# A change to a kernel

A Trainium2 kernel in raw Bass. Each change is traced through the code before it is run; then its result is given, and at the end why.

## The inputs

From the reference program:

~~~python
kernel_name = 'mk_hybrid_d1_jaxref_r8_7b8462'
~~~

The reference program's inputs, by name, type and shape:

~~~text
L0_attn_a_x: float32 [2, 1024, 128]
L0_attn_a_Wq: float32 [128, 1024]
L0_attn_a_Wkv: float32 [128, 128]
L0_attn_a_Wout: float32 [1024, 128]
L0_attn_a_bout: float32 [128]
L0_attn_a_rel_emb: float32 [32, 16]
L0_attn_b_qkv_w: float32 [128, 384]
L0_attn_b_qkv_b: float32 [384]
L0_attn_b_w1_write: float32 [128, 64]
L0_attn_b_w2_write: float32 [128, 64]
L0_attn_b_w1_read: float32 [128, 64]
L0_attn_b_w2_read: float32 [128, 64]
L0_attn_b_kv_geo_w: float32 [128, 256]
L0_attn_b_out_w: float32 [128, 128]
L0_attn_b_out_b: float32 [128]
L0_attn_b_kv_gate: float32 []
L0_attn_b_mem_scale: float32 [16]
L0_attn_b_decay_logits: float32 [16]
L0_ffn_router_w: float32 [128, 8]
L0_ffn_w1: float32 [8, 128, 512]
L0_ffn_b1: float32 [8, 512]
L0_ffn_w2: float32 [8, 512, 128]
L0_ffn_b2: float32 [8, 128]
~~~

## The kernel

This version passes the check below. Parts that the changes do not touch are left out, as marked.

~~~python
import numpy as np
import concourse.bass as bass
from concourse import mybir
from contextlib import ExitStack
F32 = mybir.dt.float32
F32R = mybir.dt.float32r
BF16 = mybir.dt.bfloat16
I32 = mybir.dt.int32
ALU = mybir.AluOpType
ACT = mybir.ActivationFunctionType
AX = mybir.AxisListType
P = 128
BATCH, SEQ, D = 2, 1024, 128
TOK = BATCH * SEQ
TILES = TOK // P
QT = SEQ // P
BANK = 512
BLK = BANK // P
# ... lines 19 to 22 left out
BIAS_W = 2 * P
BIAS_M = P + BIAS_W - 1
B_HEADS, B_DH = 16, 8
GRP = 4
REP = P // (GRP * B_DH)
PAIRS = 21
ROWS = 7 * B_HEADS
# ... lines 30 to 35 stand in the diff
    def __call__(self, ins):
        self.n += 1
        ins.then_inc(self.sem, 1)
        self.eng.wait_ge(self.sem, self.n)
class Phase:
# ... lines 41 to 45 left out
    def sem(self, name):
        sem = self.ctx.enter_context(self.nc.semaphore(f"{self.name}_{name}"))
        self.used.append(sem)
        return sem
    def psum(self, name, shape):
        return self.ctx.enter_context(self.nc.psum_tensor(f"{self.name}_{name}", shape, F32))
    def sb(self, name, shape, dt=F32):
        return self.ctx.enter_context(self.nc.sbuf_tensor(f"{self.name}_{name}", shape, dt))
# ... lines 54 to 57 left out
        for sem in self.used:
            self.nc.sync.sem_clear(sem)
        return out
def layernorm(nc, name, X, xn, xnT, ident, router=None, logit=None, beside=None):
    with Phase(nc, name) as ph:
        stats, mv = ph.sb("stats", [P, TILES, 6]), ph.sb("mv", [P, TILES, 2])
        var, dev, rstd = ph.sb("var", [P, TILES]), ph.sb("dev", [P, TILES]), ph.sb("rstd", [P, TILES])
        bank = [ph.psum(f"bank{i}", [P, BANK]) for i in range(TILES // BLK)]
        chain, var_ready, dev_ready = ph.sem("chain"), ph.sem("var_ready"), ph.sem("dev_ready")
        xn_ready, turned, copied = ph.sem("xn_ready"), ph.sem("turned"), ph.sem("copied")
        block = ph.block()
# ... lines 69 to 71 left out
        def _(dve):
            link = Chain(dve, chain)
            nc.vector.memset(xnT[:, :, 0:1], 0.0)
            for i in range(TILES):
                ins = nc.vector.bn_stats(stats[:, i, :], X[:, i, :])
            link(ins)
            for i in range(TILES):
                ins = nc.vector.bn_aggr(mv[:, i, :], stats[:, i, :])
            link(ins)
            nc.vector.tensor_scalar(var[:, :], mv[:, :, 1], EPS, None, ALU.add).then_inc(var_ready, 1)
# ... lines 82 to 88 stand in the diff
            act.wait_ge(var_ready, 1)
            nc.scalar.activation(dev[:, :], var[:, :], ACT.Sqrt).then_inc(dev_ready, 1)
            for g in range(TILES // BLK):
                act.wait_ge(turned, g + 1)
                b, at = g // (QT // BLK), 1 + (g % (QT // BLK)) * BANK
                nc.scalar.activation(xnT[:, b, at:at + BANK], bank[g][:, :], ACT.Copy).then_inc(copied, 1)
        @block.tensor
        def _(pe):
# ... lines 97 to 103 stand in the diff
                if i % BLK == 0:
                    pe.wait_ge(copied, i // BLK + 1)
                at = 1 + (i % QT) * P
                nc.tensor.matmul(logit[:, i, :], xnT[:, i // QT, at:at + P], router[:, :], start=True, stop=True)
def attention_a(nc, name, xnT, wq, KH, KL, Vd, bias_near, woa, X, ident, loaded, biased, copies, beside):
# ... lines 109 to 112 left out
    RING, SLOTS_S = 3, 3
# ... lines 114 to 147 left out
    slot, kinds = {}, []
# ... lines 149 to 152 left out
    with Phase(nc, name) as ph:
        score = [ph.psum(f"score{i}", [P, 2 * BANK]) for i in range(2)]
        bank = [ph.psum(f"slot{i}", [P, BANK]) for i in range(SLOTS_S)]
# ... lines 156 to 170 left out
        block = ph.block()
# ... lines 172 to 185 left out
        def _(pe):
# ... lines 187 to 215 left out
            def turn(g, i, half):
                dst = open_slot(slot["ab"[half], (g, i)])
                if i == 0:
                    pe.wait_ge(exp_done, (g + 1) * HS)
                for jj in range(BLK):
                    ins = nc.tensor.transpose(dst[:, jj * P:(jj + 1) * P], probs(g)[:, 2 * jj + half, i * P:(i + 1) * P], ident[:, :])
                ins.then_inc(slot_filled, 1)
# ... lines 223 to 271 left out
        def _(dve):
# ... lines 273 to 307 left out
            def add(g):
# ... lines 309 to 409 left out
def attention_b(nc, name, QS4, KS4, V9, O_all, ident, hmask, ones_r, ident_bf, later_bf, cols):
# ... lines 411 to 414 left out
    PER = len(S_STEPS)
# ... lines 416 to 419 left out
    RING, SLOTS_S = 4, 3
# ... lines 421 to 443 left out
    slot = {}
# ... lines 445 to 452 left out
    with Phase(nc, name) as ph:
        st = ph.psum("st", [P, GRP, BANK])
        bank = [ph.psum(f"slot{i}", [P, BANK]) for i in range(SLOTS_S)]
# ... lines 456 to 469 left out
        block = ph.block()
# ... lines 471 to 482 left out
        def _(pe):
# ... lines 484 to 501 left out
            def scores_t(n, pair):
# ... lines 503 to 509 left out
                for a in (2 * pair, 2 * pair + 1):
                    rows = slice(a * 32, (a + 1) * 32)
                    nc.tensor.matmul(st[:, a, lo:], KS4[rows, g, k0:k0 + P], QS4[rows, g, q0:q0 + BANK - lo], start=True, stop=False)
            def shifts_t(n, pair):
# ... lines 514 to 517 left out
                for a in (2 * pair, 2 * pair + 1):
                    rows = slice(a * 32, (a + 1) * 32)
# ... lines 520 to 535 left out
            def turn(u, blocks):
                dst = open_slot(u)
                for j in range(HALF):
                    ins = nc.tensor.transpose(dst[:, j * P:(j + 1) * P], blocks[:, j, :], ident[:, :])
                ins.then_inc(slot_filled, 1)
# ... lines 541 to 621 left out
        def _(act):
# ... lines 623 to 629 left out
            for n in range(0, STEPS + 1):
# ... lines 631 to 633 left out
                if n >= 1 and ends_chunk(n - 1):
                    i = chunks_before[n - 1]
                    act.wait_ge(pv_done, n)
                    if i >= 2:
                        act.wait_ge(slot_filled, slot["out", chunk_ends[i - 2]] + 1)
                    nc.scalar.activation(OT[i % 2][:, :], pv[:, :], ACT.Copy).then_inc(out_ready, 1)
        @block.gpsimd
        def _(pool):
            def query_alone(j):
                b, g = j // QT // NG, j // QT % NG
                at = b * SEQ + j % QT * P
                if j >= RING:
                    last = max(m for m in range((j - RING) // QT * PER, ((j - RING) // QT + 1) * PER) if tile_of(m) == j - RING)
                    pool.wait_ge(slot_filled, slot["s", last, GRP - 1] + 1)
                nc.gpsimd.tensor_tensor(alone[j % RING][:, :, :], QS4[:, g, at:at + P].bitcast(F32).unsqueeze(1).to_broadcast([P, GRP, P]),
                                        hmask.unsqueeze(2).to_broadcast([P, GRP, P]), ALU.mult).then_inc(q_alone, 1)
# ... lines 650 to 662 left out
def project_out(nc, name, O_all, blocks, w_out, bias, X, ident):
    with Phase(nc, name) as ph:
        pt = [ph.psum(f"pt{i}", [P, BANK]) for i in range(4)]
        y_ps = [ph.psum(f"y{i}", [P, BANK]) for i in range(2)]
        oT = [ph.sb(f"oT{i}", [P, blocks, P]) for i in range(2)]
        turned, y_done, y_used = ph.sem("turned"), ph.sem("y_done"), ph.sem("y_used")
        moved_act, biased = ph.sem("moved_act"), ph.sem("biased")
        block = ph.block()
# ... lines 671 to 674 left out
        def _(pe):
            def turn(i):
                for c in range(per):
                    n = i * per + c
                    if n >= 4:
                        pe.wait_ge(moved_act, n - 3)
                    for j in part(c):
                        ins = nc.tensor.transpose(pt[n % 4][:, (j % BLK) * P:(j % BLK + 1) * P],
                                                  O_all[:, i, j * P:(j + 1) * P], ident[:, :])
                    ins.then_inc(turned, 1)
            turn(0)
            for i in range(TILES):
# ... lines 687 to 694 left out
                ins.then_inc(y_done, 1)
        @block.scalar
        def _(act):
            for i in range(TILES):
                if i >= 2:
                    act.wait_ge(y_done, i - 1)
                for c in range(per):
                    act.wait_ge(turned, i * per + c + 1)
                    w = P * len(part(c))
                    nc.scalar.activation(oT[i % 2][:, c * BLK:c * BLK + len(part(c)), :].rearrange("p j q -> p (j q)"),
                                         pt[(i * per + c) % 4][:, 0:w], ACT.Copy).then_inc(moved_act, 1)
        @block.vector
        def _(dve):
            nc.vector.tensor_tensor(X[:, :, :], X[:, :, :], bias[:, :].unsqueeze(1).to_broadcast([P, TILES, D]),
                                    ALU.add).then_inc(biased, 1)
            dve.wait_ge(biased, 1)
            for i in range(TILES):
                dve.wait_ge(y_done, i + 1)
                nc.vector.tensor_tensor(X[:, i, :], X[:, i, :], y_ps[i % 2][:, 0:D], ALU.add).then_inc(y_used, 1)
def prepare_a(nc, xnT, wkv, KH, KL, Vd, beside):
    with Phase(nc, "prep_a") as ph:
# ... lines 716 to 718 left out
        block = ph.block()
        beside(block)
        @block.tensor
        def _(pe):
            for g in range(4):
                b, at = g // 2, 1 + (g % 2) * BANK
                nc.tensor.matmul(kp[g][:, :], wkv[:, 0, :], xnT[:, b, at:at + BANK],
                                 start=True, stop=True).then_inc(k_done, 1)
            for i in range(TILES):
                at = 1 + (i % QT) * P
                ins = nc.tensor.matmul(vp[i // BLK][:, (i % BLK) * P:(i % BLK + 1) * P],
                                       xnT[:, i // QT, at:at + P], wkv[:, 1, :], start=True, stop=True)
                if i % BLK == BLK - 1:
                    ins.then_inc(v_done, 1)
        @block.scalar
        def _(act):
            for g in range(4):
                act.wait_ge(k_done, g + 1)
                nc.scalar.activation(KH[:, g * BANK:(g + 1) * BANK], kp[g][:, :], ACT.Copy).then_inc(high, 1)
            for g in range(4):
                act.wait_ge(v_done, g + 1)
                nc.scalar.activation(Vd[:, g * BLK:(g + 1) * BLK, :].rearrange("p t d -> p (t d)"), vp[g][:, :], ACT.Copy)
        @block.vector
        def _(dve):
            for g in range(4):
# ... lines 744 to 750 stand in the diff
        a, ex, mask = ph.sb("a", [P, TILES, E]), ph.sb("ex", [P, TILES, E]), ph.sb("mask", [P, TILES, E])
        mask_bf = ph.sb("mask_bf", [P, TILES, E], BF16)
        tot, run, one = ph.sb("tot", [P, TILES, E]), ph.sb("run", [P, TILES, E]), ph.sb("one", [P, TILES])
        m1, m2, pos = ph.sb("m1", [P, TILES]), ph.sb("m2", [P, TILES]), ph.sb("pos", [P, TILES])
        keep, row = ph.sb("keep", [P, TILES]), ph.sb("row", [P, TILES])
        chain, shifted, exped = ph.sem("chain"), ph.sem("shifted"), ph.sem("exped")
        masked, counted = ph.sem("masked"), ph.sem("counted")
        block = ph.block()
# ... lines 759 to 761 left out
        def _(pe):
            pe.wait_ge(masked, 1)
            flat = mask_bf[:, :, :].rearrange("p t e -> p (t e)")
            nc.tensor.matmul(count[:, :, :].rearrange("p t e -> p (t e)"), upper[:, :], flat, start=True, stop=True)
            nc.tensor.matmul(total[:, :, :].rearrange("p t e -> p (t e)"), ones_bf[:, :], flat,
                             start=True, stop=True).then_inc(counted, 1)
        @block.scalar
        def _(act):
            act.wait_ge(shifted, 1)
            nc.scalar.activation(ex[:, :, :], a[:, :, :], ACT.Exp).then_inc(exped, 1)
        @block.vector
# ... lines 773 to 778 stand in the diff
            link(nc.vector.tensor_reduce(m2[:, :], ex[:, :, :], AX.X, ALU.add))
            link(nc.vector.tensor_reduce(m1[:, :], ex[:, :, :], AX.X, ALU.max))
            link(nc.vector.reciprocal(keep[:, :], m2[:, :]))
            link(nc.vector.tensor_tensor(gate[:, :], m1[:, :], keep[:, :], ALU.mult))
# ... lines 783 to 796 left out
            link(nc.vector.tensor_tensor(a[:, :, :], mask[:, :, :], ebase[:, :, :], ALU.mult))
            link(nc.vector.tensor_reduce(row[:, :], a[:, :, :], AX.X, ALU.add))
            link(nc.vector.tensor_scalar(keep[:, :], pos[:, :], float(CAP), None, ALU.is_le))
            link(nc.vector.tensor_tensor(row[:, :], row[:, :], pos[:, :], ALU.add))
            link(nc.vector.tensor_tensor(row[:, :], row[:, :], spare[:, :], ALU.subtract))
# ... lines 802 to 963 stand in the diff
    WT = 2 * QT
    with Phase(nc, "geo") as ph:
        G = ph.sb("G", [P, BATCH, 2, QT, 2, 4, H])
        T1, T2 = ph.sb("T1", [P, BATCH, WT, 6, H]), ph.sb("T2", [P, BATCH, WT, 6, H])
        L = ph.sb("L", [P, BATCH, WT, 9, H])
# ... lines 969 to 974 left out
        bank = [ph.psum(f"bank{i}", [P, BANK]) for i in range(7)]
# ... lines 976 to 978 left out
        turned, used, scored = ph.sem("turned"), ph.sem("used"), ph.sem("scored")
        nz, ez, dec_exp = ph.sem("nz"), ph.sem("ez"), ph.sem("dec_exp")
        decay_b = row_decay[0:ROWS, 0:1].to_broadcast([ROWS, BANK])
        block = ph.block()
        LINE = ((0, 1), (0, 2), (0, 3), (2, 3), (1, 3), (1, 2))
        order = [(b, g, w, c) for b in range(BATCH) for g in range(3) for w in range(2) for c in range(2)]
        PER = len(order) // BATCH
        @block.gpsimd
        def _(pool):
            constants()
        @block.tensor
        def _(pe):
# ... lines 991 to 1007 left out
            for n, (b, g, w, c) in enumerate(order):
# ... lines 1009 to 1018 left out
                ins.then_inc(turned, 1)
# ... lines 1020 to 1024 left out
        def _(act):
            nc.scalar.activation(dec_e[0:ROWS, :], decay_logits[0:ROWS, :], ACT.Exp, scale=-1.0).then_inc(dec_exp, 1)
            for i in range(TILES // 2):
                act.wait_ge(g_done, i + 1)
                b, t = i // (QT // 2), 2 * (i % (QT // 2))
                nc.scalar.activation(G[:, b, :, t:t + 2, :, :, :].rearrange("p w t a c h -> p t w (a c h)"),
                                     bank[i % 7][:, :].rearrange("p (t w k) -> p t w k", t=2, w=2), ACT.Copy).then_inc(g_moved, 1)
            for b in range(BATCH):
                act.wait_ge(lines, b + 1)
                nc.scalar.activation(T1[:, b, :, :, :].rearrange("p n c h -> p n (c h)"),
                                     L[:, b, :, 0:6, :].rearrange("p n c h -> p n (c h)"), ACT.Square).then_inc(squared, 1)
            for b in range(BATCH):
                act.wait_ge(nz, b + 1)
                nc.scalar.activation(e1[:, b * QT:(b + 1) * QT, :], z[:, b * QT:(b + 1) * QT, :], ACT.Exp, scale=-1.0).then_inc(ez, 1)
        @block.vector
        def _(dve):
# ... lines 1041 to 1053 left out
            def products(b):
# ... lines 1055 to 1062 left out
                for w in range(2):
                    rows, o = slice(w * QT, (w + 1) * QT), 3 * w
# ... lines 1065 to 1067 left out
                for w in range(2):
                    rows, o, n = slice(w * QT, (w + 1) * QT), 3 * w, 0
# ... lines 1070 to 1076 left out
            def scan(b, g):
                n = (b * 3 + g) * 4
                m = M[g % 2]
                for c in range(2):
                    dve.wait_ge(turned, n + c + 1)
# ... lines 1082 to 1091 left out
            def weigh(b):
                dve.wait_ge(scored, b + 1)
                rows = slice(b * QT, (b + 1) * QT)
                nc.vector.tensor_tensor(z[:, rows, :], s_ps[:, rows, :], scale_row[:, :].unsqueeze(1).to_broadcast([P, QT, H]),
                                        ALU.mult).then_inc(nz, 1)
            def gates(b):
                rows = slice(b * QT, (b + 1) * QT)
# ... lines 1099 to 1120 left out
def prepare_b(nc, xnT, w_kv, kv_bias, w_q, q_bias, gate, QS4, KS4, V9, hi_sign, lo_q, lo_k, ident):
    H = B_HEADS
    NG = H // GRP
    with Phase(nc, "prep_b") as ph:
# ... lines 1125 to 1135 left out
        block = ph.block()
# ... lines 1137 to 1162 left out
        def _(act):
            def high_keys(i):
                act.wait_ge(k_done, i + 1)
                nc.scalar.activation(KS4[:, :, i * P:(i + 1) * P], k_ps[i % 2][:, :].rearrange("p (g t) -> p g t", g=NG),
                                     ACT.Copy, scale=hi_sign[:, 1:2]).then_inc(k_high, 1)
            act.wait_ge(shifted, 1)
            for i in range(TILES):
# ... lines 1170 to 1176 left out
                nc.scalar.activation(QS4[:, g, t * BANK:(t + 1) * BANK], q[i % 4][:, :], ACT.Copy, scale=hi_sign[:, 0:1]).then_inc(q_high, 1)
# ... lines 1178 to 1182 left out
        def _(dve):
            nc.vector.tensor_scalar(q_shift[:, :], q_bias[:, :], -(B_DH ** -0.5), None, ALU.mult).then_inc(shifted, 1)
            def repeat(i):
# ... lines 1186 to 1188 left out
                nc.vector.tensor_copy(rep[i % 2][:, :, :, :, :].rearrange("p g a r d -> p (g a) r d"),
                                      kv[:, i, 0, :, :].unsqueeze(2).to_broadcast([P, H, REP, B_DH])).then_inc(rep_done, 1)
            def low(i):
# ... lines 1192 to 1194 left out
                nc.vector.scalar_tensor_tensor(dst, q[i % 4][:, :], lo_q, dst.bitcast(F32), ALU.mult, ALU.add).then_inc(q_low, 1)
                dve.wait_ge(k_high, i + 1)
                dst = KS4[:, :, i * P:(i + 1) * P]
                nc.vector.scalar_tensor_tensor(dst, k_ps[i % 2][:, :].rearrange("p (g t) -> p g t", g=NG), lo_k,
                                               dst.bitcast(F32), ALU.mult, ALU.add).then_inc(k_free, 1)
            for i in range(TILES):
                dve.wait_ge(kv_done, i + 1)
                nc.vector.tensor_tensor(kv[:, i, :, :, :].rearrange("p a h d -> p (a h d)"), kv_ps[i % 2][:, :],
                                        kv_bias[:, :], ALU.add).then_inc(kv_read, 1)
# ... lines 1204 to 1211 left out
        def _(pool):
            link = Chain(pool, pool_chain)
            nc.gpsimd.memset(V9[:, :, :, B_DH:], 1.0)
            for i in range(TILES):
                pool.wait_ge(kv_read, i + 1)
                for a in range(2):
                    geo = kv[:, i, 2 + a, :, :]
                    ins = nc.gpsimd.tensor_tensor(geo, geo, gate[:, i, :].unsqueeze(2).to_broadcast([P, H, B_DH]), ALU.mult)
                link(ins)
                nc.gpsimd.tensor_tensor(kv[:, i, 0, :, :], kv[:, i, 0, :, :], kv[:, i, 2, :, :], ALU.add).then_inc(keyed, 1)
                nc.gpsimd.tensor_tensor(V9[:, i, :, 0:B_DH], kv[:, i, 1, :, :], kv[:, i, 3, :, :], ALU.add)
# ... lines 1223 to 1228 left out
def tables():
# ... lines 1230 to 1238 left out
    put("prio", np.tile(E - np.arange(E), (P, TILES)))
    put("ebase", np.tile(CAP * np.arange(E), (P, TILES)))
# ... lines 1241 to 1248 left out
    copy = (r // B_DH) % REP
# ... lines 1250 to 1266 left out
    return t
def build(nc, t, out):
    ctx = ExitStack()
    with ctx:
        def sb(name, shape, dt=F32):
# ... lines 1272 to 1278 stand in the diff
        upper_bf, ones_bf = sb("upper_bf", [P, P], BF16), sb("ones_bf", [P, P], BF16)
        wkv = sb("wkv", [P, 2, 2, A_DH])
        woa, bouta = sb("woa", [P, A_HEADS * A_DH // P, D]), sb("bouta", [P, D])
        router, b1T = sb("router", [P, E]), sb("b1T", [P, FB, E])
        w_geo, qkvw, geow = sb("w_geo", [P, 4, 4 * B_HEADS]), sb("qkvw", [P, 3 * D]), sb("geow", [P, 2 * D])
        w_kv, w_q = sb("w_kv", [P, BANK]), sb("w_q", [P, B_HEADS // GRP, P])
        kv_bias, q_bias = sb("kv_bias", [P, BANK]), sb("q_bias", [P, B_HEADS // GRP])
        wob, boutb = sb("wob", [P, 1, D]), sb("boutb", [P, D])
# ... lines 1287 to 1293 stand in the diff
        KH, KL = (attn.enter_context(nc.sbuf_tensor(n, [P, TOK], F32R)) for n in ("KH", "KL"))
        Vd = attn.enter_context(nc.sbuf_tensor("Vd", [P, TILES, P], F32))
        wqa = attn.enter_context(nc.sbuf_tensor("wqa", [P, A_HEADS * A_DH], F32))
        bias_near = attn.enter_context(nc.sbuf_tensor("bias_near", [P, A_HEADS, BANK], F32))
        ph = attn.enter_context(Phase(nc, "setup"))
# ... lines 1299 to 1301 left out
        g_stored, zfill, late, small = (ph.sem(n) for n in ("g_stored", "zfill", "late", "small"))
        tables_ready, biased, cleared = ph.sem("tables_ready"), ph.sem("biased"), ph.sem("cleared")
        expanded = [ph.sem(f"expanded{i}") for i in range(2)]
        first = ExitStack()
        LATE = 10 + 4
        g_ps = first.enter_context(nc.psum_tensor("g", [P, BANK], F32))
        block = first.enter_context(nc.Block())
        @block.sync
        def _(sp):
            sp.dma_start(X[:, :, :], t["x"].rearrange("b (t p) d -> p (b t) d", p=P)).then_inc(loaded, 16)
            sp.dma_start(tab[:, :], t["table"]).then_inc(loaded, 16)
            sp.dma_start(rel[0:BUCKETS, :], t["rel_emb"]).then_inc(loaded, 16)
            for i in range(2):
                sp.dma_start(wkv[:, i, :, :], bass.AP(tensor=t["Wkv"].tensor, offset=i * A_DH, ap=[[2 * A_DH, P], [0, 2], [1, A_DH]])
                             ).then_inc(loaded, 16)
            sp.wait_ge(loaded, 16 * 5)
        @block.tensor
        def _(pe):
            pe.wait_ge(loaded, 16 * 5)
            pe.wait_ge(zeroed, 1)
            lo, hi = COLS["bucket"]
            nc.tensor.matmul(g_ps[0:A_HEADS, 0:BIAS_M], rel[:, :], tab[0:BUCKETS + 1, lo:hi], start=True, stop=True).then_inc(g_done, 1)
        @block.vector
        def _(dve):
# ... lines 1326 to 1334 stand in the diff
            @block.sync
            def _(sp):
                sp.wait_ge(g_ready, 1)
                sp.dma_start(by_dist_dram[:, :], g_sb[:, :]).then_inc(g_stored, 16)
                sp.wait_ge(g_stored, 16)
                sp.dma_start(wqa[:, :], t["Wq"]).then_inc(tables_ready, 16)
                for i in range(2):
                    heads = slice(i * A_HEADS // 2, (i + 1) * A_HEADS // 2)
                    sp.dma_start(bias_dram[:, :].rearrange("(h p) w -> h p w", p=P)[heads],
                                 bass.AP(tensor=by_dist_dram, offset=heads.start * BIAS_M + P - 1,
                                         ap=[[BIAS_M, A_HEADS // 2], [-1, P], [1, BIAS_W]])).then_inc(expanded[i], 16)
        def bias_stored(block):
            @block.sync
            def _(sp):
                for i in range(2):
                    heads = slice(i * A_HEADS // 2, (i + 1) * A_HEADS // 2)
                    sp.wait_ge(expanded[i], 16)
                    sp.dma_start(bias_near[:, heads, BANK - BIAS_W:], bias_dram[:, :].rearrange("(h p) w -> p h w", p=P)[:, heads, :]).then_inc(tables_ready, 16)
# ... lines 1353 to 1359 left out
                ):
                    sp.dma_start(dst, src).then_inc(late, 16)
        def last_loads(block):
            @block.sync
            def _(sp):
                for h in range(ROWS // B_HEADS):
                    sp.dma_start(decay[h * B_HEADS:(h + 1) * B_HEADS, :], t["decay_logits"].rearrange("(h a) -> h a", a=1)).then_inc(small, 16)
                for a in range(GRP):
                    for r in range(REP):
                        sp.dma_start(q_bias[a * 32 + r * B_DH:a * 32 + (r + 1) * B_DH, :],
                                      bass.AP(tensor=t["qkv_b"].tensor, offset=a * B_DH, ap=[[1, B_DH], [GRP * B_DH, B_HEADS // GRP]]), allow_slow_non_contiguous=True
                                      ).then_inc(small, 16)
# ... lines 1372 to 1384 stand in the diff
            nc.gpsimd.tensor_copy(w_kv[:, 0:2 * D], qkvw[:, D:]).then_inc(cleared, 1)
            nc.gpsimd.tensor_copy(w_kv[:, 2 * D:], geow[:, :]).then_inc(cleared, 1)
            nc.gpsimd.tensor_copy(w_q[:, :, :].rearrange("p g (a r d) -> p (g a) r d", a=GRP, r=REP),
                                  qkvw[:, 0:D].rearrange("p (h d) -> p h d", h=B_HEADS).unsqueeze(2).to_broadcast([P, B_HEADS, REP, B_DH])).then_inc(cleared, 1)
            pool.wait_ge(cleared, 4)
            w_lines = geow[:, :].rearrange("p (w a c h) -> p w a c h", w=2, a=2, c=4)
            for i in range(4):
                nc.gpsimd.tensor_copy(w_lines[:, i % 2, i // 2, :, :].rearrange("p c h -> p h c"),
                                      w_geo[:, i, :].rearrange("p (h c) -> p h c", c=4)).then_inc(cleared, 1)
            pool.wait_ge(cleared, 8)
# ... lines 1395 to 1411 stand in the diff
            ones_r = a.enter_context(nc.sbuf_tensor("ones_r", [P, P], F32R))
            ident_bf, later_bf = (a.enter_context(nc.sbuf_tensor(n, [P, P], BF16)) for n in ("ident_bf", "later_bf"))
            cols = [a.enter_context(nc.sbuf_tensor(f"cols{i}", [P, QT, P], F32)) for i in range(2)]
            def constants():
                nc.gpsimd.tensor_copy(ones_r[:, :], col["ones"])
# ... lines 1417 to 1422 left out
            QS4, KS4 = (a.enter_context(nc.sbuf_tensor(n, [P, B_HEADS // GRP, TOK], F32R)) for n in ("QS4", "KS4"))
            V9 = a.enter_context(nc.sbuf_tensor("V9", [P, TILES, B_HEADS, 32], F32))
            O = a.enter_context(nc.sbuf_tensor("Ob", [P, TILES, D], F32))
            lo = COLS["low"][0]
            prepare_b(nc, xnT, w_kv, kv_bias, w_q, q_bias, gate_b, QS4, KS4, V9, col["sign"],
# ... lines 1428 to 1434 stand in the diff
            @block.sync
            def _(sp):
                sp.dma_start(out.rearrange("b (t p) d -> p (b t) d", p=P), X[:, :, :]).then_inc(stored, 16)
                sp.wait_ge(stored, 16)
def kernel(**inputs):
# ... lines 1440 to 1455 left out
~~~

## The check

Each version is built for the chip and then run in the instruction-level simulator with its race detector on. The run must end, and the outputs must be finite and agree with the reference within bounds. A version can fail by a data race, a semaphore race, a deadlock, NaN or inf, wrong values, a read of memory that it has not written, or a refusal by the build. The simulator fills memory that was never written with NaN and refuses most reads of bytes that still belong to an earlier tile. The race detector takes semaphore waits and drains, with what follows from them, as order. Queue order serves between TensorE's matmuls and transposes, except in the row-tile case below; on another engine it does not order a compute instruction's write after an earlier compute instruction's read, whatever the distance. It also counts as data races, when nothing orders them, two engines on one PSUM bank and 32-partition quadrant, reads included; two matmuls from different row tiles of one tiling mode into one bank and quadrant; and two Pool instructions in which different Q7 cores both read or both write the same 16 partitions, the cores being counted from each operand's start partition. A wait on an engine's compute instruction covers its earlier compute instructions. Most reads of SBUF or PSUM bytes last written under another tensor's name are refused, padding included.

## Change 1, to the kernel above

~~~diff
--- before.py
+++ after.py
@@ -30,6 +30,7 @@
 E, F, CAP = 8, 512, TOK // 8
 FB = F // P
 SLOTS = E * CAP
+DW = D + 4
 class Chain:
     def __init__(self, eng, sem):
         self.eng, self.sem, self.n = eng, sem, 0
@@ -82,7 +83,7 @@
             dve.wait_ge(dev_ready, 1)
             link(nc.vector.reciprocal(rstd[:, :], dev[:, :]))
             for i in range(TILES):
-                nc.vector.tensor_scalar(xn[:, i, :], X[:, i, :], mv[:, i, 0:1], rstd[:, i:i + 1],
+                nc.vector.tensor_scalar(xn[:, i, 0:D], X[:, i, :], mv[:, i, 0:1], rstd[:, i:i + 1],
                                         ALU.subtract, ALU.mult).then_inc(xn_ready, 1)
         @block.scalar
         def _(act):
@@ -97,7 +98,7 @@
             for i in range(TILES):
                 pe.wait_ge(xn_ready, i + 1)
                 j = i % BLK
-                ins = nc.tensor.transpose(bank[i // BLK][:, j * P:(j + 1) * P], xn[:, i, :], ident[:, :])
+                ins = nc.tensor.transpose(bank[i // BLK][:, j * P:(j + 1) * P], xn[:, i, 0:D], ident[:, :])
                 if j == BLK - 1:
                     ins.then_inc(turned, 1)
             for i in range(TILES if router is not None else 0):
@@ -744,7 +745,7 @@
                 dve.wait_ge(high, g + 1)
                 nc.vector.tensor_tensor(KL[:, g * BANK:(g + 1) * BANK], kp[g][:, :],
                                         KH[:, g * BANK:(g + 1) * BANK].bitcast(F32), ALU.subtract)
-def route(nc, name, logit, consts, slot, gate):
+def route(nc, name, logit, consts, slot, gate, token):
     upper, ones_bf, prio, ebase, spare = consts
     with Phase(nc, name) as ph:
         count, total = (ph.psum(n, [P, BANK // E, E])[:, 0:TILES, :] for n in ("count", "total"))
@@ -773,6 +774,7 @@
         def _(dve):
             link = Chain(dve, chain)
             nc.vector.memset(one[:, :], 1.0)
+            nc.vector.tensor_scalar(token, spare[:, :], -(SLOTS + 1.0), None, ALU.add)
             link(nc.vector.tensor_reduce(m1[:, :], logit[:, :, :], AX.X, ALU.max))
             nc.vector.tensor_tensor(a[:, :, :], logit[:, :, :], wide(m1), ALU.subtract).then_inc(shifted, 1)
             dve.wait_ge(exped, 1)
@@ -802,162 +804,128 @@
             link(nc.vector.tensor_tensor(row[:, :], row[:, :], keep[:, :], ALU.mult))
             link(nc.vector.tensor_tensor(row[:, :], row[:, :], spare[:, :], ALU.add))
             nc.vector.tensor_scalar(slot[:, :], row[:, :], -1.0, None, ALU.add)
-def experts(nc, name, xn, X, slot, gate, b1T, b2_dram, w1_dram, w2_dram, xe_dram, ye_dram, ident):
+def experts(nc, name, xn, X, slot, gate, b1T, w1, w2, b2, weights, xe_dram, ye_dram, ident):
     with Phase(nc, name) as ph:
-        NW = 2
-        w1 = [ph.sb(f"w1_{i}", [P, F]) for i in range(NW)]
-        w2 = [ph.sb(f"w2_{i}", [P, FB, D]) for i in range(NW)]
-        b2 = [ph.sb(f"b2_{i}", [P, D]) for i in range(NW)]
-        xe = [ph.sb(f"xe{i}", [P, 2, D]) for i in range(NW)]
-        xeT = [ph.sb(f"xeT{i}", [P, CAP]) for i in range(NW)]
-        hT = [ph.sb(f"hT{i}", [P, FB, CAP]) for i in range(NW)]
-        ye = [ph.sb(f"ye{i}", [P, 2, D]) for i in range(NW)]
+        RING = 2
+        xe = ph.sb("xe", [P, SLOTS // P, DW])
+        xeT = [ph.sb(f"xeT{i}", [P, CAP]) for i in range(RING)]
+        hT = [ph.sb(f"hT{i}", [P, FB, CAP]) for i in range(RING)]
+        ye = [ph.sb(f"ye{i}", [P, 2, D]) for i in range(RING)]
         back = ph.sb("back", [P, TILES, D])
-        t_ps = [ph.psum(f"t{i}", [P, BANK])[:, 0:CAP] for i in range(2)]
-        h_ps = [ph.psum(f"h{i}", [P, 2, CAP]) for i in range(4)]
-        y_ps = [ph.psum(f"y{i}", [P, BLK, D])[:, 0:2, :] for i in range(2)]
-        sent = ph.sem("sent")
-        w1_ready, w2_ready = [ph.sem(f"w1_ready{i}") for i in range(NW)], [ph.sem(f"w2_ready{i}") for i in range(NW)]
-        xe_ready = [ph.sem(f"xe_ready{i}") for i in range(NW)]
-        turned, xeT_ready, h_done = ph.sem("turned"), ph.sem("xeT_ready"), ph.sem("h_done")
+        t_ps = [ph.psum(f"t{i}", [P, BANK])[:, 0:CAP] for i in range(RING)]
+        h_ps = [ph.psum(f"h{i}", [P, 2, CAP]) for i in range(2 * RING)]
+        y_ps = [ph.psum(f"y{i}", [P, BLK, D])[:, 0:2, :] for i in range(RING)]
+        sent, turned, xeT_ready, h_done = ph.sem("sent"), ph.sem("turned"), ph.sem("xeT_ready"), ph.sem("h_done")
         relu_act, relu_dve, y_done, ye_ready = ph.sem("relu_act"), ph.sem("relu_dve"), ph.sem("y_done"), ph.sem("ye_ready")
-        stored = [ph.sem(f"stored{i}") for i in range(NW)]
+        xe_ready = [ph.sem(f"xe_ready{e}") for e in range(E)]
+        returned = [ph.sem(f"returned{i}") for i in range(RING)]
         fetched = [ph.sem(f"fetched{i}") for i in range(TILES // BLK)]
         block = ph.block()
-        ITS = E // NW
-        def first_layer(eng, e, i):
-            eng.dma_start(w1[i][:, :], bass.AP(tensor=w1_dram.tensor, offset=e * (D * F), ap=[[F, P], [1, F]])).then_inc(w1_ready[i], 16)
         @block.gpsimd
         def _(pool):
             for i in range(TILES):
                 pool.indirect_dma_start(out=xe_dram[:, :], out_offset=bass.IndirectOffsetOnAxis(ap=slot[:, i:i + 1], axis=0),
                                         in_=xn[:, i, :], in_offset=None).then_inc(sent, 16)
-            def rows(e, i):
-                pool.dma_start(xe[i][:, :, :], bass.AP(tensor=xe_dram, offset=e * (CAP * D),
-                                                       ap=[[D, P], [P * D, 2], [1, D]])).then_inc(xe_ready[i], 16)
-            pool.wait_ge(sent, 16 * TILES)
-            for i in range(NW):
-                rows(i, i)
-            with pool.Fori(0, ITS - 1) as it:
-                for i in range(NW):
-                    pool.wait_ge(turned, it * NW + i + 1)
-                    rows((it + 1) * NW + i, i)
-            for i in range(NW):
-                pool.wait_ge(stored[i], 16 * (ITS + 1))
-            for i in range(TILES):
-                pool.indirect_dma_start(out=back[:, i, :], out_offset=None, in_=ye_dram[:, :],
-                                        in_offset=bass.IndirectOffsetOnAxis(ap=slot[:, i:i + 1], axis=0)).then_inc(fetched[i // BLK], 16)
+            for e in range(E):
+                pool.wait_ge(ye_ready, e + 1)
+                for c in range(2):
+                    token = xe[:, 2 * e + c, D:D + 1].bitcast(I32)
+                    pool.indirect_dma_start(out=ye_dram[:, :], out_offset=bass.IndirectOffsetOnAxis(ap=token, axis=0),
+                                            in_=ye[e % RING][:, c, :], in_offset=None).then_inc(returned[e % RING], 16)
         @block.sync
         def _(sp):
-            def second_layer(e, i):
-                sp.dma_start(w2[i][:, :, :], bass.AP(tensor=w2_dram.tensor, offset=e * (F * D),
-                                                     ap=[[D, P], [P * D, FB], [1, D]])).then_inc(w2_ready[i], 16)
-                sp.dma_start(b2[i][:, :], bass.AP(tensor=b2_dram.tensor, offset=e * D, ap=[[0, P], [1, D]])).then_inc(w2_ready[i], 16)
-            for i in range(NW):
-                first_layer(sp, i, i)
-                second_layer(i, i)
-            def body(it, last):
-                for i in range(NW):
-                    n = it * NW + i
-                    if not last:
-                        sp.wait_ge(ye_ready, n + 2)
-                        second_layer((it + 1) * NW + i, i)
-                    sp.wait_ge(ye_ready, n + 2)
-                    sp.dma_start(bass.AP(tensor=ye_dram, offset=n * (CAP * D),
-                                         ap=[[D, P], [P * D, 2], [1, D]]), ye[i][:, :, :]).then_inc(stored[i], 16)
-            with sp.Fori(0, ITS - 1) as it:
-                body(it, False)
-            body(ITS - 1, True)
+            sp.wait_ge(sent, 16 * TILES)
+            for e in range(E):
+                sp.dma_start(xe[:, 2 * e:2 * e + 2, :], bass.AP(tensor=xe_dram, offset=e * (CAP * DW),
+                                                                ap=[[DW, P], [P * DW, 2], [1, DW]])).then_inc(xe_ready[e], 16)
+            for i in range(RING):
+                sp.wait_ge(returned[i], 32 * (E // RING))
+            for i in range(TILES // BLK):
+                sp.dma_start(back[:, i * BLK:(i + 1) * BLK, :], bass.AP(tensor=ye_dram, offset=i * (BLK * P * D),
+                                                                       ap=[[D, P], [P * D, BLK], [1, D]])).then_inc(fetched[i], 16)
         @block.tensor
         def _(pe):
-            for sem in (xeT_ready, ye_ready):
-                pe.sem_inc(sem, 1)
-            for sem in (relu_act, relu_dve):
-                pe.sem_inc(sem, 2)
-            for sem in stored:
-                pe.sem_inc(sem, 16)
-            def turn(it, i):
-                n = it * NW + i
-                pe.wait_ge(xe_ready[i], (it + 1) * 16)
-                if not (isinstance(it, int) and it == 0):
-                    pe.wait_ge(xeT_ready, n)
+            def turn(e):
+                pe.wait_ge(xe_ready[e], 16)
+                if e >= RING:
+                    pe.wait_ge(xeT_ready, e - RING + 1)
                 for c in range(2):
-                    ins = nc.tensor.transpose(t_ps[i][:, c * P:(c + 1) * P], xe[i][:, c, :], ident[:, :])
+                    ins = nc.tensor.transpose(t_ps[e % RING][:, c * P:(c + 1) * P], xe[:, 2 * e + c, 0:D], ident[:, :])
                 ins.then_inc(turned, 1)
-            def first(it, i):
-                n = it * NW + i
-                pe.wait_ge(xeT_ready, n + 2)
-                pe.wait_ge(w1_ready[i], (it + 1) * 16)
-                pe.wait_ge(relu_act, n + 1)
-                pe.wait_ge(relu_dve, n + 1)
+            def first(e):
+                pe.wait_ge(xeT_ready, e + 1)
+                pe.wait_ge(weights[e], 48)
+                if e >= RING:
+                    pe.wait_ge(relu_act, e - RING + 1)
+                    pe.wait_ge(relu_dve, e - RING + 1)
                 for f in range(FB):
-                    ins = nc.tensor.matmul(h_ps[2 * i + f // 2][:, f % 2, :], w1[i][:, f * P:(f + 1) * P], xeT[i][:, :],
+                    ins = nc.tensor.matmul(h_ps[2 * (e % RING) + f // 2][:, f % 2, :], w1[:, e, f * P:(f + 1) * P], xeT[e % RING][:, :],
                                            start=True, stop=True)
                     if f % 2:
                         ins.then_inc(h_done, 1)
-            def second(it, i):
-                n = it * NW + i
-                pe.wait_ge(relu_act, n + 3)
-                pe.wait_ge(relu_dve, n + 3)
-                pe.wait_ge(w2_ready[i], (it + 1) * 32)
-                pe.wait_ge(ye_ready, n + 1)
+            def second(e):
+                pe.wait_ge(relu_act, e + 1)
+                pe.wait_ge(relu_dve, e + 1)
+                if e >= RING:
+                    pe.wait_ge(ye_ready, e - RING + 1)
                 for c in range(2):
                     for f in range(FB):
-                        ins = nc.tensor.matmul(y_ps[i][:, c, :], hT[i][:, f, c * P:(c + 1) * P], w2[i][:, f, :],
+                        ins = nc.tensor.matmul(y_ps[e % RING][:, c, :], hT[e % RING][:, f, c * P:(c + 1) * P], w2[:, e, f, :],
                                                start=f == 0, stop=f == FB - 1)
                 ins.then_inc(y_done, 1)
-            assert NW == 2
-            turn(0, 0)
-            turn(0, 1)
-            first(0, 0)
-            with pe.Fori(0, ITS - 1) as it:
-                first(it, 1)
-                turn(it + 1, 0)
-                second(it, 0)
-                first(it + 1, 0)
-                turn(it + 1, 1)
-                second(it, 1)
-            first(ITS - 1, 1)
-            second(ITS - 1, 0)
-            second(ITS - 1, 1)
+            turn(0)
+            turn(1)
+            first(0)
+            for e in range(E):
+                if e + 1 < E:
+                    first(e + 1)
+                if e + 2 < E:
+                    turn(e + 2)
+                second(e)
         @block.scalar
         def _(act):
-            def body(it, last):
-                for i in range(NW):
-                    n = it * NW + i
-                    act.wait_ge(turned, n + 1)
-                    nc.scalar.activation(xeT[i][:, :], t_ps[i][:, :], ACT.Copy).then_inc(xeT_ready, 1)
-                    act.wait_ge(h_done, 2 * n + 1)
-                    for f in range(2):
-                        ins = nc.scalar.activation(hT[i][:, f, :], h_ps[2 * (i % 2)][:, f, :], ACT.Relu,
-                                                   bias=b1T[:, f, bass.ds(n, 1)])
-                    ins.then_inc(relu_act, 1)
-                    if not last:
-                        act.wait_ge(h_done, 2 * n + 2)
-                        first_layer(act, (it + 1) * NW + i, i)
-            with act.Fori(0, ITS - 1) as it:
-                body(it, False)
-            body(ITS - 1, True)
+            def copy(e):
+                act.wait_ge(turned, e + 1)
+                if e >= RING:
+                    act.wait_ge(h_done, 2 * (e - RING) + 2)
+                nc.scalar.activation(xeT[e % RING][:, :], t_ps[e % RING][:, :], ACT.Copy).then_inc(xeT_ready, 1)
+            def relu(e):
+                act.wait_ge(h_done, 2 * e + 1)
+                if e >= RING:
+                    act.wait_ge(y_done, e - RING + 1)
+                for f in range(2):
+                    ins = nc.scalar.activation(hT[e % RING][:, f, :], h_ps[2 * (e % RING)][:, f, :], ACT.Relu, bias=b1T[:, f, e:e + 1])
+                ins.then_inc(relu_act, 1)
+            copy(0)
+            copy(1)
+            relu(0)
+            for e in range(E):
+                if e + 1 < E:
+                    relu(e + 1)
+                if e + 2 < E:
+                    copy(e + 2)
         @block.vector
         def _(dve):
-            def body(it):
-                for i in range(NW):
-                    n = it * NW + i
-                    dve.wait_ge(h_done, 2 * n + 2)
-                    for f in range(2, FB):
-                        ins = nc.vector.tensor_scalar(hT[i][:, f, :], h_ps[2 * (i % 2) + 1][:, f % 2, :],
-                                                      b1T[:, f, bass.ds(n, 1)], 0.0, ALU.add, ALU.max)
-                    ins.then_inc(relu_dve, 1)
-                    dve.wait_ge(w2_ready[i], (it + 1) * 32)
-                    dve.wait_ge(y_done, n + 1)
-                    dve.wait_ge(stored[i], (it + 1) * 16)
-                    nc.vector.tensor_tensor(ye[i][:, :, :], y_ps[i][:, :, :],
-                                            b2[i][:, :].unsqueeze(1).to_broadcast([P, 2, D]), ALU.add).then_inc(ye_ready, 1)
-            with dve.Fori(0, ITS) as it:
-                body(it)
+            def relu(e):
+                dve.wait_ge(h_done, 2 * e + 2)
+                if e >= RING:
+                    dve.wait_ge(y_done, e - RING + 1)
+                for f in range(2, FB):
+                    ins = nc.vector.tensor_scalar(hT[e % RING][:, f, :], h_ps[2 * (e % RING) + 1][:, f % 2, :],
+                                                  b1T[:, f, e:e + 1], 0.0, ALU.add, ALU.max)
+                ins.then_inc(relu_dve, 1)
+            relu(0)
+            for e in range(E):
+                if e + 1 < E:
+                    relu(e + 1)
+                dve.wait_ge(y_done, e + 1)
+                if e >= RING:
+                    dve.wait_ge(returned[e % RING], 32 * (e // RING))
+                nc.vector.tensor_tensor(ye[e % RING][:, :, :], y_ps[e % RING][:, :, :],
+                                        b2[:, e, :].unsqueeze(1).to_broadcast([P, 2, D]), ALU.add).then_inc(ye_ready, 1)
             for i in range(TILES):
                 if i % BLK == 0:
-                    dve.wait_ge(fetched[i // BLK], 16 * BLK)
+                    dve.wait_ge(fetched[i // BLK], 16)
                 nc.vector.scalar_tensor_tensor(X[:, i, :], back[:, i, :], gate[:, i:i + 1], X[:, i, :], ALU.mult, ALU.add)
 def geometry(nc, xnT, w_geo, sel, decay_logits, scale_row, kv_gate, gate, ident, constants):
     H = B_HEADS
@@ -1272,7 +1240,7 @@
             return ctx.enter_context(nc.sbuf_tensor(name, shape, dt))
         def dram(name, shape):
             return nc.dram_tensor(name, shape, F32, kind="Internal")
-        X, xn, xnT = sb("X", [P, TILES, D]), sb("xn", [P, TILES, D]), sb("xnT", [P, BATCH, SEQ + 1])
+        X, xn, xnT = sb("X", [P, TILES, D]), sb("xn", [P, TILES, DW]), sb("xnT", [P, BATCH, SEQ + 1])
         tab = sb("tab", [P, TABLE_W])
         col = {k: tab[:, lo:hi] for k, (lo, hi) in COLS.items()}
         ident = col["ident"]
@@ -1287,7 +1255,8 @@
         kv_gate, scale_row, decay = sb("kv_gate", [P, 1]), sb("scale_row", [P, B_HEADS]), sb("decay", [P, 1])
         slot, gate = sb("slot", [P, TILES], I32), sb("gate", [P, TILES])
         bias_dram = dram("bias_by_query_and_key", [A_HEADS * P, BIAS_W])
-        by_dist_dram, xe_dram, ye_dram = dram("bias_by_distance", [B_HEADS, BIAS_M]), dram("to_experts", [SLOTS + TOK, D]), dram("from_experts", [SLOTS + TOK, D])
+        by_dist_dram = dram("bias_by_distance", [B_HEADS, BIAS_M])
+        xe_dram, ye_dram = ([dram(f"{n}{k}", [SLOTS + TOK, w]) for k in range(2)] for n, w in (("to_experts", DW), ("from_experts", D)))
         def row(a, n, offset=0):
             return bass.AP(tensor=a.tensor, offset=offset, ap=[[0, P], [1, n]])
         attn = ExitStack()
@@ -1326,9 +1295,11 @@
             nc.vector.memset(rel[BUCKETS:BUCKETS + 1, :], 1.0).then_inc(zeroed, 1)
             nc.vector.memset(bias_near[:, :, 0:BANK - BIAS_W], 0.0)
             nc.vector.memset(kv_bias[:, 2 * D:], 0.0)
+            nc.vector.memset(xn[:, :, D + 1:], 0.0)
             dve.wait_ge(g_done, 1)
             nc.vector.tensor_copy(g_sb[:, :], g_ps[0:A_HEADS, 0:BIAS_M]).then_inc(g_ready, 1)
             nc.vector.tensor_copy(upper_bf[:, :], col["upper"])
+            nc.vector.tensor_scalar(xn[:, :, D].bitcast(I32), col["spare"], -1.0, None, ALU.add)
             nc.vector.tensor_copy(ones_bf[:, :], col["ones"])
         first.close()
         def fills(block):
@@ -1372,13 +1343,14 @@
                 for f in range(FB):
                     sp.dma_start(b1T[:, f, :], t["b1"][:, f * P:(f + 1) * P].rearrange("e p -> p e"), allow_slow_non_contiguous=True).then_inc(small, 16)
                 sp.wait_ge(cleared, 1)
-                sp.dma_start(bass.AP(tensor=xe_dram, offset=0, ap=[[D, P], [P * D, TILES], [1, D]]), xn[:, :, :]).then_inc(zfill, 16)
-                sp.dma_start(bass.AP(tensor=ye_dram, offset=SLOTS * D, ap=[[D, P], [P * D, TILES], [1, D]]), xn[:, :, :]).then_inc(zfill, 16)
-                sp.wait_ge(zfill, 32)
+                for k in range(2):
+                    sp.dma_start(bass.AP(tensor=xe_dram[k], offset=0, ap=[[DW, P], [P * DW, TILES], [1, DW]]), xn[:, :, :]).then_inc(zfill, 16)
+                    sp.dma_start(bass.AP(tensor=ye_dram[k], offset=0, ap=[[D, P], [P * D, TILES], [1, D]]), xn[:, :, 0:D]).then_inc(zfill, 16)
+                sp.wait_ge(zfill, 64)
                 sp.wait_ge(late, 16 * LATE)
                 sp.wait_ge(small, 16 * (ROWS // B_HEADS + GRP * REP + FB))
         def copies(pool):
-            nc.gpsimd.memset(xn[:, :, :], 0.0).then_inc(cleared, 1)
+            nc.gpsimd.memset(xn[:, :, 0:D], 0.0).then_inc(cleared, 1)
             pool.wait_ge(late, 16 * LATE)
             nc.gpsimd.tensor_tensor(X[:, :, :], X[:, :, :], bouta[:, :].unsqueeze(1).to_broadcast([P, TILES, D]),
                                     ALU.add).then_inc(biased, 1)
@@ -1395,17 +1367,27 @@
             pool.wait_ge(biased, 1)
         layernorm(nc, "a_ln", X, xn, xnT, ident, beside=fills)
         prepare_a(nc, xnT, wkv[:, :, :, :].rearrange("p a b d -> p a (b d)"), KH, KL, Vd, bias_stored)
-        def moe(name):
-            with nc.psum_tensor(name + "_logit", [P, BANK // E, E], F32) as banked:
-                logit = banked[:, 0:TILES, :]
-                layernorm(nc, name + "_ln", X, xn, xnT, ident, router, logit)
-                route(nc, name + "_route", logit,
-                      (upper_bf, ones_bf) + tuple(col[k].rearrange("p (t e) -> p t e", t=TILES) for k in ("prio", "ebase"))
-                      + (col["spare"],), slot, gate)
-            experts(nc, name + "_experts", xn, X, slot, gate, b1T, t["b2"], t["w1"], t["w2"], xe_dram, ye_dram, ident)
+        def moe(name, k):
+            with Phase(nc, name + "_weights") as w:
+                w1, w2, b2 = w.sb("w1", [P, E, F]), w.sb("w2", [P, E, FB, D]), w.sb("b2", [P, E, D])
+                weights = [w.sem(f"expert{e}") for e in range(E)]
+                def loads(block):
+                    @block.sync
+                    def _(sp):
+                        for e in range(E):
+                            sp.dma_start(w1[:, e, :], t["w1"][e]).then_inc(weights[e], 16)
+                            sp.dma_start(w2[:, e, :, :], t["w2"][e].rearrange("(f p) d -> p f d", p=P)).then_inc(weights[e], 16)
+                            sp.dma_start(b2[:, e, :], row(t["b2"], D, e * D)).then_inc(weights[e], 16)
+                with nc.psum_tensor(name + "_logit", [P, BANK // E, E], F32) as banked:
+                    logit = banked[:, 0:TILES, :]
+                    layernorm(nc, name + "_ln", X, xn, xnT, ident, router, logit, loads)
+                    route(nc, name + "_route", logit,
+                          (upper_bf, ones_bf) + tuple(col[k].rearrange("p (t e) -> p t e", t=TILES) for k in ("prio", "ebase"))
+                          + (col["spare"],), slot, gate, xn[:, :, D].bitcast(I32))
+                experts(nc, name + "_experts", xn, X, slot, gate, b1T, w1, w2, b2, weights, xe_dram[k], ye_dram[k], ident)
         with attn:
             attention_a(nc, "attn_a", xnT, wqa, KH, KL, Vd, bias_near, woa, X, ident, (tables_ready, 16 * 3), biased, copies, last_loads)
-        moe("moe1")
+        moe("moe1", 0)
         layernorm(nc, "b_ln", X, xn, xnT, ident)
         with ExitStack() as a:
             gate_b = a.enter_context(nc.sbuf_tensor("gate_b", [P, TILES, B_HEADS], F32))
@@ -1428,7 +1410,7 @@
                       tab[:, lo:lo + 1], tab[:, lo + 1:lo + 2], ident)
             attention_b(nc, "attn_b", QS4, KS4, V9, O, ident, col["hmask"], ones_r, ident_bf, later_bf, cols)
             project_out(nc, "out_b", O, 1, wob, boutb, X, ident)
-        moe("moe2")
+        moe("moe2", 1)
         with Phase(nc, "store") as ph:
             stored = ph.sem("stored")
             block = ph.block()
~~~

### Trace

1. The diff, in order:
- `DW = 132`. The layernorm writes and transposes `xn[:, i, 0:D]`.
- `route` gains `token` and one DVE write.
- `experts` is rewritten: `Fori` loops become unrolled; weights become resident; one `xe` tile of `[P,16,132]`; per-expert `xe_ready`; `returned`, `fetched`. Results are scattered by token, and `back` is read with plain DMAs.
- `xn` is `[P,16,132]`; there are two copies each of `xe_dram` and `ye_dram`.
- Setup writes columns D and D+1.. of `xn`; the fills become four DMAs with `zfill` 64; the memset narrows to `0:D`.
- `moe` opens a weights phase whose loads sit beside the layernorm.

2. Sizes. SLOTS = 8*256 = 2048 = TOK, so each DRAM buffer has 4096 rows. The visible chain in `route` ends `row*keep + spare`, then -1. A dropped token thus goes to `spare-1`, and a kept one to `ebase+pos-1`, in 0..2047. The table line of `spare` is left out. The old use needs `spare-1` in the rows from 2048 up; the new use needs `spare = 2049 + t*128 + p`. The constant `-(SLOTS + 1.0)` agrees with that base. The permutation cannot be read, only taken as the natural one.

3. Who writes every byte of `xn` before the fills read all 132 columns? Columns 0..127: the Pool memset with `cleared`, and `sp.wait_ge(cleared, 1)` precedes the DMAs. Columns 129..131: the DVE memset in setup. Column 128: `tensor_scalar(xn[:, :, D].bitcast(I32), col["spare"], -1.0...)`, after `g_done`, which PE raises only after `loaded` 80, so `tab` has landed. These column writes are in an earlier block and are disjoint. The fp32 ALU is exact below 2^24, and the bitcast keeps the element size. The layernorm a_ln touches only `0:D`. No hole is left.

4. Do the fills cover what is read? `xe_dram[k]` gets rows t*128+p, all of 0..2047, with token column 2048+slot. Expert e reads rows e*256..e*256+255, for e=7 up to 2047. `ye_dram[k]` rows 0..2047 become zero, so dropped tokens read back zero. Rows from 2048 are dump rows and are never read. `zfill` counts 4*16 = 64. Both k have their own copies, so moe2 does not find moe1's tokens in unfilled slots.

5. Can the return scatter name one row twice? A filled slot carries its own token, 0..2047, and the visible slot arithmetic gives a token one slot. An unfilled slot carries 2048+slot, distinct from all others. No index repeats within a DMA or between DMAs; the maximum is 4095, inside 4096 rows.

6. `token` write in `route`: DVE writes `spare-2049` as int32 into `xn` column D. Neighbours are `memset(one)` and the reduce of `logit`; neither touches it. The readers are Pool scatters in the next block. In moe2 the earlier readers are moe1's scatters, all covered by `sp.wait_ge(sent, 256)`.

7. PE and ACT by hand. PE: turn0, turn1, first0, then first1, turn2, second0; first2, turn3, second1; and so on. ACT: copy0, copy1, relu0, then relu1, copy2; relu2, copy3.
- first1 needs `xeT_ready` 2: copy1, no blocker.
- turn2 needs `xeT_ready` 1. second0 needs `relu_act` 1 and `relu_dve` 1.
- copy2 needs `turned` 3 and `h_done` 2. first2 needs `xeT_ready` 3 and both relus 1.
- relu2 needs `h_done` 5 and `y_done` 1; second0 precedes first2 on PE.
- Middle, e=4: first5 needs `xeT_ready` 6 and relus 4; copy5 follows relu4 on ACT, which needs `y_done` 3 from second2, already issued.
- Last: first7 at e=6, no turn8; second7 needs relus 8 and `ye_ready` 6.
No cycle appears.

8. DVE: relu0, relu1, add0, relu2, add1, relu3, add2. add2 waits `returned[0]` 32, which is expert 0's two scatters; Pool issues those on `ye_ready` 1. Could different increments meet 32? The next ones on `returned[0]` come after `ye_ready` 3, that is after add2, so no. For e=6 the wait is 96, after three uses. SP's final wait is 32*4 = 128 on each, every scatter.

9. Ring reuse:
- `t_ps`: turn(e) waits for copy(e-2), value e-1.
- `xeT`: copy(e) waits `h_done` 2e-2, both increments of first(e-2).
- `h_ps`: both relus at e-1. `hT`: each writer waits `y_done` e-1.
- `y_ps`: second(e) waits `ye_ready` e-1.
Bank conflict while first(e) is half finished? Relu on ACT reads `h_ps[2*(e%2)]` after f=1, while PE writes f=2,3 in the other bank. Banks total 2+4+2 = 8, with `logit` already closed. In `y_ps`, chain c=0 is complete before c=1 starts, so clearing the bits does not disturb finished data.

10. Pool reads `xe[:, 2e+c, D:D+1]` with no wait on `xe_ready`. The order comes from `ye_ready` e+1, which DVE raises after `y_done`, after PE's wait on `xe_ready[e]` 16. That is a full chain. DVE reads `b2` through `y_done` after `weights[e]` 48, the sum of exactly three DMAs. The Trainium skill's DMA page says only the full count proves landing, and these waits are full counts.

11. Removed waits: the `sem_inc` seeds are gone, and the `e >= RING` guards replace them. The xe DMAs on SP wait `sent` 256, so scatter-before-read is ordered. The `back` DMAs follow `returned`, and each `fetched[i]` gets one DMA, 16.

12. Weight loads start in the layernorm block and are waited for in the experts block; the tiles live in the outer phase, so no other tile takes the bytes. In-flight DMAs across blocks already occur: `expanded` is raised in a_ln and waited for in prep_a. PE's waits of 48 for all e precede the clears. The phase exit and layernorm's use of `beside` are partly left out.

13. Space and operands: weights 16384+16384+4096 = 36864 bytes, experts 8448+2048+8192+2048+8192 = 28928. That is far below what attention b holds in QS4, KS4 and V9 alone (98304). `xn` grows 256 bytes during attention; that total cannot be formed. The scatter sends 132 elements to rows of 132. Pool touches no PSUM.

14. Weighing: no fault was followed to a failure. The riskiest new access is the token-indexed scatter to `ye_dram` and its plain read-back. It is closed by `sp.wait_ge(returned[i], 32 * (E // RING))` and the distinct fill tokens. What remains is the unseen permutation in `spare` and the small growth of `xn`. The forecast is a pass.

Verdict before the run: it passes the check (chance of passing: 84 in 100).

### Result

The version passed the check. It also gave the right result on a Trainium2 chip.

## Why change 1 passed

A near version read memory that it had not written, or went out of bounds:

~~~text
RuntimeError: Attempt to read data for sbuf tensor tab (id: 9) accessed memory that's uninitialized
~~~

From that version to this one:

~~~diff
--- before.py
+++ after.py
@@ -1297,8 +1297,8 @@
             nc.vector.memset(kv_bias[:, 2 * D:], 0.0)
             nc.vector.memset(xn[:, :, D + 1:], 0.0)
-            nc.vector.tensor_scalar(xn[:, :, D].bitcast(I32), col["spare"], -1.0, None, ALU.add)
             dve.wait_ge(g_done, 1)
             nc.vector.tensor_copy(g_sb[:, :], g_ps[0:A_HEADS, 0:BIAS_M]).then_inc(g_ready, 1)
             nc.vector.tensor_copy(upper_bf[:, :], col["upper"])
+            nc.vector.tensor_scalar(xn[:, :, D].bitcast(I32), col["spare"], -1.0, None, ALU.add)
             nc.vector.tensor_copy(ones_bf[:, :], col["ones"])
         first.close()
~~~

The easiest place to break is the new setup line that seeds the token column, `nc.vector.tensor_scalar(xn[:, :, D].bitcast(I32), col["spare"], -1.0, None, ALU.add)`. It reads `tab`, which SP fills by DMA, on an engine that never waits on `loaded` in the printed lines. Its protection is indirect. PE waits `loaded` for `16 * 5`, exactly the five DMAs issued (X, tab, rel and two for wkv), then raises `g_done` with its matmul. DVE passes `dve.wait_ge(g_done, 1)` before the read.

In the near version the same line stood above that wait. Nothing then held DVE until `tab` had landed, and the simulator stopped with "sbuf tensor tab ... memory that's uninitialized". The order `tab` DMA, full count on `loaded`, matmul, `g_done` is what the message shows to be missing. The rule comes from the DMA skill page: data has landed only once the full increment has arrived, and the reader must be ordered after it. The passing kernel's copies of `col["upper"]` and `col["ones"]` are protected by the same wait.

The version also gave the right result on a chip. A chip run of the near version was not run.

The trace in hindsight. The forecast was right. Step 3 decided it: it traced the read of `col["spare"]` through `g_done` to `loaded` 80, the edge whose absence broke the near version. Step 14 ranked the `ye_dram` scatter as riskier, though that access was soundly closed. Steps 2, 12 and 13 rested in part on left-out lines: the values of `spare`, the phase exit with the use of `beside`, and the attention space total. The pass settles for this run that the fit in SBUF holds and that the `spare` layout matches `t*128 + p`.

To carry over. When a setup instruction newly reads a table loaded by DMA, check that it stands after a wait on its own engine that leads, directly or through another engine's increment, to the DMA's full count. Its place among neighbours that do not read the table proves nothing.
